# A change to a kernel

A Trainium2 kernel in Tile for eight cores. Each change is traced through the code before it is run; then its result is given, and at the end why.

## The inputs

From the reference program:

~~~python
kernel_name = 'mk_macaron_d1_jaxref_r2_6da5e8'
~~~

The reference program's inputs, by name, type and shape, before any split over the cores:

~~~text
L0_attn_x: bfloat16 [8, 1024, 512]
L0_attn_Wq: bfloat16 [512, 512]
L0_attn_bq: bfloat16 [512]
L0_attn_Wk: bfloat16 [512, 512]
L0_attn_bk: bfloat16 [512]
L0_attn_Wv: bfloat16 [512, 512]
L0_attn_bv: bfloat16 [512]
L0_attn_Wo: bfloat16 [512, 512]
L0_attn_bo: bfloat16 [512]
L0_ffn_w_router: bfloat16 [512, 32]
L0_ffn_w_gate: bfloat16 [32, 512, 512]
L0_ffn_w_up: bfloat16 [32, 512, 512]
L0_ffn_w_down: bfloat16 [32, 512, 512]
~~~

## The kernel

This version passes the check below.

~~~python
import numpy as np
import concourse.bass as bass
import concourse.tile as tile
from concourse import mybir, replica_groups
from concourse.replica_groups import CoreAddress
F32 = mybir.dt.float32
F16 = mybir.dt.float16
BF16 = mybir.dt.bfloat16
I32 = mybir.dt.int32
U32 = mybir.dt.uint32
ALU = mybir.AluOpType
ACT = mybir.ActivationFunctionType
AX = mybir.AxisListType
GROUPS = [list(range(8))]
T, D, E, C = 8192, 512, 32, 320
MS = 108
CS = 3 * MS
EPS = 1e-5
def input_shard_spec():
    ax = ("core_a", "core_b", "hbm")
    return {
        "L0_ffn_w_gate": (ax, None, None),
        "L0_ffn_w_up": (ax, None, None),
        "L0_ffn_w_down": (ax, None, None),
    }
def _consts():
    p = np.arange(128)
    j = np.arange(8)
    c = np.arange(CS)
    slot = (c % MS) * 3 + c // MS
    slot = np.where(slot < C, slot, -1)
    e = np.arange(E)
    f32 = np.concatenate(
        [
            np.tile(e - 64.0, (128, 1)),
            np.tile((e % 4) * 8 * CS + (e // 4) * CS, (128, 1)),
        ],
        1,
    ).astype(np.float32)
    tid1 = np.repeat(j[None, :] * 128 + p[:, None] + 1, E, axis=1)
    tid2 = np.repeat((j // 2)[None, :] * 256 + p[:, None] * 2 + (j % 2)[None, :] + 1, E, axis=1)
    perm = np.where((p[None, :] % 32 < 16) & (p[:, None] == p[None, :] + 16), -1.0, 0.0)
    perm = perm + ((p[None, :] % 32 >= 16) & (p[:, None] == p[None, :] - 16))
    f16 = np.concatenate(
        [
            (p[:, None] < p[None, :]),
            np.ones((128, 128)),
            np.eye(128),
            np.tile(slot, (128, 1)),
            tid1,
            tid2,
            np.tile(e - 64.0, (128, 8)),
            perm,
        ],
        1,
    ).astype(np.float16)
    r, a = p[:32] // 4, p[:32] % 4
    s4 = (a[:, None] == np.arange(4)[None, :]).astype(np.float16)
    sel = np.concatenate([s4, s4 * (1024.0 * r[:, None])], 1).astype(np.float16)
    mask = np.repeat((np.arange(8)[None, :] < np.arange(8)[:, None])[:, :, None], 128, 2)
    inv = 1.0 / 10000.0 ** (np.arange(0, 32, 2, dtype=np.float32) / 32)
    fr = np.arange(1024, dtype=np.float32)[None, :] * inv[:, None]
    ang = np.tile(fr, (8, 1))
    rope = np.stack([np.cos(ang), np.sin(ang)], 1).astype(np.float16)
    return f32, f16, sel, mask.astype(np.float16), rope
def kernel(tc, ins, outs):
    nc = tc.nc
    from contextlib import ExitStack
    x_in = ins["L0_attn_x"]
    xflat = x_in.rearrange("b t d -> (b t) d") if hasattr(x_in, "rearrange") else x_in[:, :, :].rearrange("b t d -> (b t) d")
    out = outs[0]
    pid = nc.partition_id()
    cf32, cf16, csel, cmask, crope = _consts()
    import ml_dtypes
    with ExitStack() as st:
        cp = st.enter_context(tc.tile_pool(name="const", bufs=1))
        wp = st.enter_context(tc.tile_pool(name="wts", bufs=1))
        big = st.enter_context(tc.tile_pool(name="big", bufs=1))
        xpool = st.enter_context(tc.tile_pool(name="xpool", bufs=1))
        lnp = st.enter_context(tc.tile_pool(name="lnp", bufs=3))
        x0 = big.tile([128, 8, D], BF16, name="x0")
        for h in range(2):
            nc.sync.dma_start(
                out=x0[:, 4 * h : 4 * h + 4, :],
                in_=x_in[bass.ds(pid, 1), 512 * h : 512 * h + 512, :].rearrange("b (j p) d -> p (b j) d", p=128),
            )
        kf16 = cp.tile([128, cf16.shape[1]], F16, name="kf16")
        nc.scalar.dma_start(out=kf16[:], in_=nc.inline_tensor(cf16, name="kf16c")[:, :])
        wr = cp.tile([128, 4, E], BF16, name="wr")
        nc.scalar.dma_start(out=wr[:], in_=ins["L0_ffn_w_router"][:, :].rearrange("(k p) e -> p k e", p=128))
        kf32 = cp.tile([128, 64], F32, name="kf32")
        nc.scalar.dma_start(out=kf32[:], in_=nc.inline_tensor(cf32, name="kf32c")[:, :])
        ksel = cp.tile([32, 8], F16, name="ksel")
        nc.scalar.dma_start(out=ksel[:], in_=nc.inline_tensor(csel, name="kselc")[:, :])
        kmask = cp.tile([8, 128], F16, name="kmask")
        nc.sync.dma_start(
            out=kmask[:],
            in_=nc.inline_tensor(cmask, name="kmaskc")[bass.ds(pid, 1), :, :].rearrange("b r p -> (b r) p"),
        )
        U, ones, ident = kf16[:, 0:128], kf16[:, 128:256], kf16[:, 256:384]
        slotc = kf16[:, 384 : 384 + CS]
        tids = [kf16[:, 384 + CS + 256 * i : 384 + CS + 256 * (i + 1)] for i in range(2)]
        o = 384 + CS + 512
        eio = kf16[:, o : o + 256].rearrange("p (j e) -> p j e", e=E)
        perm = kf16[:, o + 256 : o + 384]
        rbase = kf32[:, 32:64].unsqueeze(1).to_broadcast([128, 8, 32])
        wg = wp.tile([128, 4, 4, D], BF16, name="wg")
        wu = wp.tile([128, 4, 4, D], BF16, name="wu")
        wd = wp.tile([128, 4, 4, D], BF16, name="wd")
        def load_expert(a, w, n):
            return nc.sync.dma_start(
                out=w[:, a, :, :], in_=ins[f"L0_ffn_w_{n}"][a, :, :].rearrange("(k p) f -> p k f", p=128)
            )
        for a in range(3):
            for w, n in ((wg, "gate"), (wu, "up"), (wd, "down")):
                load_expert(a, w, n)
        wnat = xpool.tile([128, 4, 4, D], BF16, name="x2")
        identb = cp.tile([128, 128], BF16, name="identb")
        bqk = cp.tile([128, 3, 4], BF16, name="bqk")
        brow = cp.tile([128, 2, D], BF16, name="brow")
        cossin = cp.tile([128, 2, 1024], F16, name="cossin")
        bqkf = cp.tile([128, 3, 4], F32, name="bqkf")
        epst = cp.tile([128, 1], F32, name="epst")
        nc.vector.memset(epst[:], EPS)
        wT = {n: wp.tile([128, 4, D], BF16, name=f"wT{n}") for n in ("q", "k", "v", "o")}
        def wait_for(load, after):
            tc.add_manual_dep(
                load.ins,
                after.ins.name,
                mybir.DependencyInfo(mybir.DependencyClass.Sync, mybir.DependencyReason.DATA),
                reason="stays behind what is more urgent",
            )
        def load_between(after):
            for w, n in ((wg, "gate"), (wu, "up")):
                wait_for(load_expert(3, w, n), after)
        def late_loads(after):
            loads = [load_expert(3, wd, "down")]
            for i, n in enumerate(("q", "k", "v", "o")):
                loads.append(
                    nc.sync.dma_start(
                        out=wnat[:, i, :, :], in_=ins[f"L0_attn_W{n}"][:, :].rearrange("(k p) d -> p k d", p=128)
                    )
                )
            loads.append(
                nc.sync.dma_start(
                    out=identb[:],
                    in_=nc.inline_tensor(np.eye(128).astype(ml_dtypes.bfloat16), name="identbc")[:, :],
                )
            )
            loads.append(nc.sync.dma_start(out=cossin[:], in_=nc.inline_tensor(crope, name="ropec")[:, :, :]))
            loads.append(
                nc.sync.dma_start(out=brow[:, 1, :], in_=ins["L0_attn_bo"][:].unsqueeze(0).to_broadcast([128, D]))
            )
            for i, n in enumerate(("bq", "bk", "bv")):
                loads.append(
                    nc.sync.dma_start(out=bqk[:, i, :], in_=ins[f"L0_attn_{n}"][:].rearrange("(k p) -> p k", p=128))
                )
            for load in loads:
                wait_for(load, after)
        def prep_weights(pp):
            for i, n in enumerate(("v", "k", "q", "o")):
                for kd in range(4):
                    pt = pp.tile([128, D], BF16, name="ptr")
                    for ko in range(4):
                        nc.tensor.transpose(
                            pt[:, 128 * ko : 128 * ko + 128],
                            wnat[:, "qkvo".index(n), ko, 128 * kd : 128 * kd + 128],
                            identb[:],
                        )
                    eng = nc.vector.tensor_copy if kd % 2 else nc.scalar.copy
                    eng(out=wT[n][:, kd, :], in_=pt[:])
            nc.vector.tensor_copy(out=bqkf[:], in_=bqk[:])
        def stats(src, n, rows, tagp):
            st6 = lnp.tile([128, n, 6], F32, name=f"st6{tagp}")
            mv = lnp.tile([128, n, 2], F32, name=f"mv{tagp}")
            for i in range(n):
                nc.vector.bn_stats(out=st6[:rows, i, :], in_=src(i))
            for i in range(n):
                nc.vector.bn_aggr(out=mv[:rows, i, :], in_=st6[:rows, i, :])
            return mv
        def rstd_act(mv, n, rows, tagp):
            y = lnp.tile([128, n], F32, name=f"ly{tagp}")
            nc.scalar.activation(out=y[:rows], in_=mv[:rows, :, 1], func=ACT.Sqrt, bias=epst[:rows, 0:1], scale=1.0)
            nc.vector.reciprocal(out=y[:rows], in_=y[:rows])
            return y
        def rstd_dve(mv, n, rows, tagp):
            v = lnp.tile([128, n], F32, name=f"lv{tagp}")
            y = lnp.tile([128, n], F32, name=f"ly{tagp}")
            t = lnp.tile([128, n], F32, name=f"lt{tagp}")
            w = lnp.tile([128, n], F32, name=f"lw{tagp}")
            nc.vector.tensor_scalar(out=v[:rows], in0=mv[:rows, :, 1], scalar1=EPS, scalar2=None, op0=ALU.add)
            nc.vector.tensor_scalar(
                out=w[:rows], in0=mv[:rows, :, 1], scalar1=EPS, scalar2=-0.5, op0=ALU.add, op1=ALU.mult
            )
            nc.vector.tensor_scalar(
                out=y[:rows].bitcast(I32),
                in0=v[:rows].bitcast(I32),
                scalar1=-0.5,
                scalar2=1597463007.0,
                op0=ALU.mult,
                op1=ALU.add,
            )
            for _ in range(3):
                nc.vector.tensor_tensor(out=t[:rows], in0=y[:rows], in1=y[:rows], op=ALU.mult)
                nc.vector.tensor_tensor(out=t[:rows], in0=t[:rows], in1=w[:rows], op=ALU.mult)
                nc.vector.scalar_tensor_tensor(
                    out=y[:rows], in0=t[:rows], scalar=1.5, in1=y[:rows], op0=ALU.add, op1=ALU.mult
                )
            return y
        def norm_dve(src, dst, n, rows, mv, y):
            for i in range(n):
                nc.vector.tensor_scalar(
                    out=dst(i),
                    in0=src(i),
                    scalar1=mv[:rows, i, 0:1],
                    scalar2=y[:rows, i : i + 1],
                    op0=ALU.subtract,
                    op1=ALU.mult,
                )
        def norm_act(src, dst, n, rows, mv, y, tagp):
            nb = lnp.tile([128, n], F32, name=f"nb{tagp}")
            nc.vector.scalar_tensor_tensor(
                out=nb[:rows], in0=mv[:rows, :, 0], scalar=-1.0, in1=y[:rows], op0=ALU.mult, op1=ALU.mult
            )
            for i in range(n):
                nc.scalar.activation(
                    out=dst(i),
                    in_=src(i),
                    func=ACT.Identity,
                    bias=nb[:rows, i : i + 1],
                    scale=y[:rows, i : i + 1],
                )
        def transpose_tiles(pp, src, n, rows, dst, col):
            for i in range(n):
                pt = pp.tile([128, 4, 128], F16, name="ptr")
                for k in range(4):
                    nc.tensor.transpose(
                        pt[:, k, :rows], src[:rows, i, 128 * k : 128 * k + 128], ident[:rows, :rows]
                    )
                eng = nc.scalar.copy if i % 2 == 0 else nc.vector.tensor_copy
                eng(out=dst[:, :, col(i) : col(i) + rows], in_=pt[:, :, :rows])
        ytab = [nc.dram_tensor(f"ytab{l}", [4 * 8 * CS, D], BF16) for l in range(2)]
        xall = nc.dram_tensor("xall", [T, D], F16)
        mg = st.enter_context(tc.tile_pool(name="mg", bufs=1))
        class Route:
            def __init__(self, l):
                self.l = l
                self.m = mg.tile([128, 8], F32, name="mx")
                self.eq = mg.tile([128, 8, E], F16, name="eq")
                self.idx = mg.tile([128, 8], F16, name="idx")
                self.OH = mg.tile([128, 8, E], F16, name="OH")
                self.cnt = mg.tile([1, E], F16, name="cnt")
                self.call = mg.tile([8, E], F16, name="call")
            def run(self, lg, pc):
                self.lg = lg
                nc.vector.tensor_reduce(out=self.m[:], in_=lg, axis=AX.X, op=ALU.max)
                self.mb = self.m[:].unsqueeze(2).to_broadcast([128, 8, E])
                nc.vector.tensor_tensor(out=self.eq[:], in0=lg, in1=self.mb, op=ALU.is_equal)
                nc.vector.tensor_tensor(out=self.eq[:], in0=self.eq[:], in1=eio, op=ALU.mult)
                nc.vector.tensor_reduce(out=self.idx[:], in_=self.eq[:], axis=AX.X, op=ALU.min)
                nc.vector.tensor_tensor(
                    out=self.OH[:], in0=eio, in1=self.idx[:].unsqueeze(2).to_broadcast([128, 8, E]), op=ALU.is_equal
                )
                for j in range(8):
                    nc.tensor.matmul(
                        pc[0:1, 0:E], lhsT=ones[:, 0:1], rhs=self.OH[:, j, :], start=(j == 0), stop=(j == 7)
                    )
                nc.vector.tensor_copy(out=self.cnt[:], in_=pc[0:1, 0:E])
                gather_small(self.call, self.cnt)
        def gather_small(dst, src):
            with tc.collective(replica_groups=GROUPS, shared_outs=[dst[:]], sems=1) as cc:
                inc = cc.remote_dma_broadcast_einops(
                    dst[:], src[:], remote_sem=cc.sems[0], repeat="R p f -> S (R p) f"
                )
                cc.wait_inc(cc.sems[0], inc, acquire=[dst[:]])
        def moe(l, rt, logits, gather_src, counted, extra, between, tail):
            with ExitStack() as ms:
                sp = ms.enter_context(tc.tile_pool(name=f"m{l}", bufs=1))
                hp = ms.enter_context(tc.tile_pool(name=f"h{l}", bufs=2))
                pp = ms.enter_context(
                    tc.tile_pool(name=f"mp{l}", bufs=2, space=bass.MemoryType.PSUM, reuse_waits="tile")
                )
                def bank(name):
                    return pp.tile([128, 512], F32, name=name)
                if logits is not None:
                    rt.run(logits(sp, pp, bank), bank("up"))
                lg, mb, OH, call = rt.lg, rt.mb, rt.OH, rt.call
                OHf = OH[:].rearrange("p j e -> p (j e)")
                prb = bank("yp")
                pr = prb[:, 0:256]
                nc.tensor.matmul(pr, lhsT=U, rhs=OHf, start=True, stop=False)
                for s in range(1, 8):
                    nc.tensor.matmul(
                        prb[:, s * E : 256], lhsT=ones, rhs=OHf[:, : (8 - s) * E], start=False, stop=False
                    )
                counted(
                    nc.tensor.matmul(
                        pr,
                        lhsT=kmask[:],
                        rhs=call[:].unsqueeze(1).to_broadcast([8, 8, E]),
                        start=False,
                        stop=True,
                    )
                )
                LT = sp.tile([128, 8, E], F16, name=f"LT{l}")
                nc.vector.tensor_tensor(
                    out=LT[:], in0=OH[:], in1=tids[l].rearrange("p (j e) -> p j e", e=E), op=ALU.mult
                )
                t2 = sp.tile([128, 8, E], F32, name=f"t2{l}")
                nc.vector.tensor_tensor(
                    out=t2[:], in0=pr.rearrange("p (j e) -> p j e", e=E), in1=OH[:], op=ALU.mult
                )
                pos = sp.tile([128, 8], F32, name=f"pos{l}")
                nc.vector.tensor_reduce(out=pos[:], in_=t2[:], axis=AX.X, op=ALU.add)
                OP = sp.tile([128, 8, CS], F16, name=f"OP{l}")
                ptab = bank("up")
                for j in range(8):
                    nc.vector.tensor_scalar(
                        out=OP[:, j, :], in0=slotc, scalar1=pos[:, j : j + 1], scalar2=None, op0=ALU.is_equal
                    )
                    nc.tensor.matmul(
                        ptab[0:32, 0:CS], lhsT=LT[:, j, :], rhs=OP[:, j, :], start=(j == 0), stop=(j == 7)
                    )
                tab = sp.tile([32, CS], F16, name=f"tab{l}")
                nc.vector.tensor_copy(out=tab[:], in_=ptab[0:32, 0:CS])
                tin = sp.tile([32, CS], F16, name=f"tin{l}")
                with tc.collective(replica_groups=GROUPS, shared_outs=[tin[:]], sems=1) as cc:
                    inc = cc.remote_dma_broadcast_einops(
                        tin[:], tab[:], remote_sem=cc.sems[0], rearrange="R (S a) f -> S (R a) f"
                    )
                    cc.wait_inc(cc.sems[0], inc, acquire=[tin[:]])
                ind = sp.tile([32, CS], F16, name=f"ind{l}")
                nc.vector.tensor_scalar(out=ind[:], in0=tin[:], scalar1=1.0, scalar2=None, op0=ALU.min)
                pib = bank("yp")
                pidx = pib[:, 0:12].rearrange("p (i a) -> p i a", a=4)
                for i in range(3):
                    cols = slice(i * MS, (i + 1) * MS)
                    nc.tensor.matmul(pidx[:MS, i, :], lhsT=tin[:, cols], rhs=ksel[:, 0:4], start=True, stop=False)
                    nc.tensor.matmul(pidx[:MS, i, :], lhsT=ind[:, cols], rhs=ksel[:, 4:8], start=False, stop=True)
                gi = sp.tile([128, 3, 4], I32, name=f"gi{l}")
                nc.vector.tensor_scalar(
                    out=gi[:MS], in0=pidx[:MS], scalar1=-1.0, scalar2=0.0, op0=ALU.add, op1=ALU.max
                )
                xg = sp.tile([128, 12, D], gather_src.dtype, name=f"xg{l}")
                for a in range(4):
                    for i in range(3):
                        last = nc.gpsimd.indirect_dma_start(
                            out=xg[:MS, 3 * a + i, :],
                            out_offset=None,
                            in_=gather_src,
                            in_offset=bass.IndirectOffsetOnAxis(ap=gi[:MS, i, a : a + 1], axis=0),
                        )
                with tc.issue_after(last.ins):
                    extra(hp, last)
                L = sp.tile([128, 8, E], F32, name=f"L{l}")
                nc.vector.tensor_tensor(out=L[:], in0=lg, in1=mb, op=ALU.subtract)
                gate = mg.tile([128, 8], F32, name="gate")
                acc = sp.tile([128, 8], F32, name=f"acc{l}")
                nc.vector.tensor_scalar(
                    out=acc[:], in0=pos[:], scalar1=float(C), scalar2=0.5, op0=ALU.is_lt, op1=ALU.mult
                )
                nc.vector.tensor_tensor(out=t2[:], in0=OH[:], in1=rbase, op=ALU.mult)
                rowf = sp.tile([128, 8], F32, name=f"rowf{l}")
                nc.vector.tensor_reduce(out=rowf[:], in_=t2[:], axis=AX.X, op=ALU.add)
                posc = sp.tile([128, 8], F32, name=f"posc{l}")
                nc.vector.tensor_scalar(
                    out=posc[:], in0=pos[:], scalar1=float(C - 1), scalar2=None, op0=ALU.min
                )
                nc.vector.tensor_tensor(out=rowf[:], in0=rowf[:], in1=posc[:], op=ALU.add)
                rowi = mg.tile([128, 8], I32, name="rowi")
                nc.vector.tensor_copy(out=rowi[:], in_=rowf[:])
                nc.scalar.activation(out=L[:], in_=L[:], func=ACT.Exp)
                nc.vector.tensor_reduce(out=gate[:], in_=L[:], axis=AX.X, op=ALU.add)
                nc.vector.reciprocal(out=gate[:], in_=gate[:])
                nc.vector.tensor_tensor(out=gate[:], in0=gate[:], in1=acc[:], op=ALU.mult)
                yt = ytab[l][:, :].rearrange("(a r p i) d -> a r p (i d)", a=4, r=8, i=3)
                yv = [yt[a] for a in range(4)]
                arrivals = []
                with tc.collective(replica_groups=GROUPS, shared_outs=list(yv), sems=5) as cc:
                    for a in range(4):
                        if l == 0:
                            xgn = hp.tile([128, 3, D], F16, name="xgn")
                            src = lambda i: xg[:MS, 3 * a + i, :]
                            dst = lambda i: xgn[:MS, i, :]
                            mv = stats(src, 3, MS, "g")
                            y = (rstd_act if a < 2 else rstd_dve)(mv, 3, MS, "g")
                            norm_dve(src, dst, 3, MS, mv, y)
                        else:
                            xgn = xg[:, 3 * a : 3 * a + 3, :]
                        xT = hp.tile([128, 4, CS], F16, name="xT")
                        transpose_tiles(pp, xgn, 3, MS, xT, lambda i: MS * i)
                        for i0, i1 in ((0, 3),) if a < 3 else ((0, 2), (2, 3)):
                            cols = slice(MS * i0, MS * i1)
                            nc_ = MS * (i1 - i0)
                            hT = hp.tile([128, 4, CS], BF16, name="hT")
                            for mf in range(4):
                                gp = bank("gp")
                                up = bank("up")
                                for w, ps in ((wg, gp), (wu, up)):
                                    for k in range(4):
                                        nc.tensor.matmul(
                                            ps[:, 0:nc_],
                                            lhsT=w[:, a, k, 128 * mf : 128 * mf + 128],
                                            rhs=xT[:, k, cols],
                                            start=(k == 0),
                                            stop=(k == 3),
                                        )
                                sg = hp.tile([128, CS], BF16, name="sg")
                                nc.scalar.activation(out=sg[:, 0:nc_], in_=gp[:, 0:nc_], func=ACT.Silu)
                                nc.vector.tensor_tensor(
                                    out=hT[:, mf, 0:nc_], in0=up[:, 0:nc_], in1=sg[:, 0:nc_], op=ALU.mult
                                )
                            yS = hp.tile([128, 3, D], BF16, name="yS")
                            for i in range(i1 - i0):
                                yp = bank("yp")
                                for k in range(4):
                                    lastmm = nc.tensor.matmul(
                                        yp[:MS],
                                        lhsT=hT[:, k, i * MS : (i + 1) * MS],
                                        rhs=wd[:, a, k, :],
                                        start=(k == 0),
                                        stop=(k == 3),
                                    )
                                eng = nc.vector.tensor_copy if i % 2 else nc.scalar.copy
                                lastev = eng(out=yS[:MS, i, :], in_=yp[:MS])
                            ysrc = yS[:MS, 0 : i1 - i0, :].rearrange("p i d -> p (i d)")
                            ydst = yv[a][:, :, D * i0 : D * i1]
                            inc = cc.remote_dma_broadcast_einops(
                                ydst, ysrc, remote_sem=cc.sems[len(arrivals)], repeat="R p f -> S R p f"
                            )
                            arrivals.append((inc, ydst))
                            if a < 3:
                                between(hp, a, lastev)
                    for n, (inc, ydst) in enumerate(arrivals):
                        cc.wait_inc(cc.sems[n], inc, acquire=[ydst])
                with tc.issue_after(lastmm.ins), tc.issue_after(lastev.ins):
                    tail(pp)
            return gate, rowi
        def gather_y(l, gy, rowi, j):
            return nc.gpsimd.indirect_dma_start(
                out=gy[:, j, :],
                out_offset=None,
                in_=ytab[l][:, :],
                in_offset=bass.IndirectOffsetOnAxis(ap=rowi[:, j : j + 1], axis=0),
            )
        x1 = big.tile([128, 8, D], F32, name="x1")
        xn = big.tile([128, 8, D], F16, name="xn")
        def logits0(sp, pp, bank):
            for h in range(2):
                src = lambda i: x0[:, 4 * h + i, :]
                dst = lambda i: xn[:, 4 * h + i, :]
                mv = stats(src, 4, 128, f"a{h}")
                y = rstd_act(mv, 4, 128, f"a{h}")
                if h == 0:
                    norm_act(src, dst, 4, 128, mv, y, "a")
                else:
                    norm_dve(src, dst, 4, 128, mv, y)
            xnT = sp.tile([128, 4, 1024], F16, name="xnT")
            lg = bank("gp")[:, 0:256].rearrange("p (j e) -> p j e", e=E)
            transpose_tiles(pp, xn, 8, 128, xnT, lambda i: 128 * i)
            for j in range(8):
                for k in range(4):
                    nc.tensor.matmul(
                        lg[:, j, :],
                        lhsT=xnT[:, k, 128 * j : 128 * j + 128],
                        rhs=wr[:, k, :],
                        start=(k == 0),
                        stop=(k == 3),
                    )
            return lg
        def add_half_norm(hp, dst, src, js):
            halves = []
            for j in js:
                xh = hp.tile([128, D], F16, name="xh")
                halves.append(
                    nc.gpsimd.tensor_scalar(out=xh[:], in0=xn[:, j, :], scalar1=0.5, scalar2=None, op0=ALU.mult)
                )
                nc.gpsimd.tensor_tensor(out=dst[:, j, :], in0=xh[:], in1=src[:, j, :], op=ALU.add)
            return halves
        def between0(hp, a, after):
            for half in add_half_norm(hp, x1, x0, range(3 * a, min(3 * a + 3, 8))):
                wait_for(half, after)
        def tail0(pp):
            prep_weights(pp)
            dummy = lnp.tile([128, 1], F32, name="dummy")
            nc.scalar.activation(out=dummy[:], in_=epst[:], func=ACT.Sqrt)
        gate, rowi = moe(0, Route(0), logits0, xflat, load_between, lambda hp, i: late_loads(i), between0, tail0)
        gy = mg.tile([128, 8, D], BF16, name="gy")
        xa = big.tile([128, 8, D], F16, name="x0")
        PEO = {mybir.EngineType.PE, mybir.EngineType.Activation}
        xav = xall[:, :].rearrange("(r q p j) d -> q r p (j d)", r=8, q=4, p=128)
        sc = 1.0 / float(np.sqrt(32.0))
        x2 = xpool.tile([128, 8, D], F32, name="x2")
        lgS = big.tile([128, 8, E], F32, name="lgS")
        with ExitStack() as as_:
            ap_ = as_.enter_context(tc.tile_pool(name="att", bufs=1, reuse_waits="tile"))
            wk = as_.enter_context(tc.tile_pool(name="attw", bufs=2, reuse_waits="tile"))
            xaT = ap_.tile([128, 4, 1024], F16, name="xaT")
            qT = ap_.tile([128, 4, 1024], F16, name="qT")
            kT = ap_.tile([128, 4, 1024], F16, name="kT")
            v = ap_.tile([128, 8, D], F16, name="v")
            oT = ap_.tile([128, 4, 1024], F16, name="oT")
            cneg = ap_.tile([128, 1], F32, name="cneg")
            def qk(n, dst, bi, g, h, psm, names, on_dve):
                cs = slice(512 * h, 512 * h + 512)
                pm = psm.tile([128, 512], F32, name=names[0])
                for k in range(4):
                    nc.tensor.matmul(
                        pm[:],
                        lhsT=wT[n][:, k, 128 * g : 128 * g + 128],
                        rhs=xaT[:, k, cs],
                        start=(k == 0),
                        stop=(k == 3),
                    )
                q0 = wk.tile([128, 512], F16, name="q0")
                bias = bqkf[:, bi, g : g + 1]
                if on_dve:
                    nc.vector.tensor_scalar(out=q0[:], in0=pm[:], scalar1=bias, scalar2=None, op0=ALU.add)
                else:
                    nc.scalar.activation(out=q0[:], in_=pm[:], func=ACT.Identity, bias=bias, scale=1.0)
                yield
                pr = psm.tile([128, 512], F32, name=names[1])
                nc.tensor.matmul(pr[:], lhsT=perm, rhs=q0[:], start=True, stop=True)
                ta = wk.tile([128, 512], F16, name="ta")
                tb = wk.tile([128, 512], F16, name="tb")
                nc.gpsimd.tensor_tensor(out=ta[:], in0=q0[:], in1=cossin[:, 0, cs], op=ALU.mult)
                nc.vector.tensor_tensor(out=tb[:], in0=pr[:], in1=cossin[:, 1, cs], op=ALU.mult)
                nc.vector.tensor_tensor(out=dst[:, g, cs], in0=ta[:], in1=tb[:], op=ALU.add)
                yield
            with tc.tile_pool(name="pq1", bufs=2, space=bass.MemoryType.PSUM, reuse_waits="tile") as pp:
                mvs, rss, pms = {}, {}, {}
                for j in range(8):
                    gather_y(0, gy, rowi, j)
                with tc.manual_schedule(engines=PEO | {mybir.EngineType.DVE}):
                    for jj in range(12):
                        if jj < 8:
                            j = jj
                            nc.vector.scalar_tensor_tensor(
                                out=x1[:, j, :],
                                in0=gy[:, j, :],
                                scalar=gate[:, j : j + 1],
                                in1=x1[:, j, :],
                                op0=ALU.mult,
                                op1=ALU.add,
                            )
                            mvs[j] = stats(lambda i: x1[:, j, :], 1, 128, "b")
                            y = rss[j] = lnp.tile([128, 1], F32, name="lyb")
                            nc.scalar.activation(
                                out=y[:], in_=mvs[j][:, :, 1], func=ACT.Sqrt, bias=epst[:, 0:1], scale=1.0
                            )
                        if 1 <= jj < 9:
                            j = jj - 1
                            nc.vector.reciprocal(out=rss[j][:], in_=rss[j][:])
                            norm_act(
                                lambda i: x1[:, j, :], lambda i: xa[:, j, :], 1, 128, mvs[j], rss[j], "b"
                            )
                        if 2 <= jj < 10:
                            j = jj - 2
                            transpose_tiles(pp, xa[:, j : j + 1, :], 1, 128, xaT, lambda i: 128 * j)
                        if 3 <= jj < 11:
                            j = jj - 3
                            pms[j] = pm = pp.tile([128, 512], F32, name="pm")
                            for k in range(4):
                                nc.tensor.matmul(
                                    pm[:],
                                    lhsT=xaT[:, k, 128 * j : 128 * j + 128],
                                    rhs=wT["v"][:, k, :],
                                    start=(k == 0),
                                    stop=(k == 3),
                                )
                        if jj >= 4:
                            j = jj - 4
                            (nc.scalar.copy if j % 2 else nc.vector.tensor_copy)(out=v[:, j, :], in_=pms[j][:])
                for u in [("k", kT, 1, 0, 0), ("k", kT, 1, 0, 1), ("q", qT, 0, 0, 0), ("q", qT, 0, 0, 1)]:
                    for _ in qk(*u, pp, ("pm", "pr"), False):
                        pass
                m4 = ap_.tile([128, 4], F32, name="m4")
                for hd in range(4):
                    ps = pp.tile([128, 512], F32, name="smp")
                    nc.tensor.matmul(
                        ps[:],
                        lhsT=qT[32 * hd : 32 * hd + 32, 0, 0:1024:8],
                        rhs=kT[32 * hd : 32 * hd + 32, 0, 0:1024:2],
                        start=True,
                        stop=True,
                        tile_position=(32 * hd, 0),
                    )
                    nc.vector.tensor_reduce(out=m4[:, hd : hd + 1], in_=ps[:], axis=AX.X, op=ALU.max)
                m1 = ap_.tile([128, 1], F32, name="m1")
                nc.vector.tensor_reduce(out=m1[:], in_=m4[:], axis=AX.X, op=ALU.add)
                m1h = ap_.tile([128, 1], F16, name="m1h")
                nc.vector.tensor_scalar(out=m1h[:], in0=m1[:], scalar1=-1.35 * sc / 512.0, scalar2=None, op0=ALU.mult)
                pcn = pp.tile([128, 512], F32, name="smp")
                nc.tensor.matmul(pcn[:, 0:1], lhsT=ones, rhs=m1h[:], start=True, stop=True)
                nc.vector.tensor_copy(out=cneg[:], in_=pcn[:, 0:1])
                for j in range(8):
                    nc.gpsimd.tensor_tensor(out=x1[:, j, :], in0=x1[:, j, :], in1=brow[:, 1, :], op=ALU.add)
            xnT2 = ap_.tile([128, 4, 256], F16, name="xnT2")
            smax = ap_.tile([128, 16], F32, name="smax")
            smin = ap_.tile([128, 16], F32, name="smin")
            def send_xn(qc):
                with tc.collective(replica_groups=GROUPS, shared_outs=[xav[qc]], sems=1) as cc:
                    inc = cc.remote_dma_broadcast_einops(
                        xav[qc],
                        xn[:, 2 * qc : 2 * qc + 2, :].rearrange("p j d -> p (j d)"),
                        remote_sem=cc.sems[0],
                        repeat="R p f -> S R p f",
                    )
                    cc.wait_inc(cc.sems[0], inc, acquire=[xav[qc]])
            def token_tail(pss, psm, qc):
                js = (2 * qc, 2 * qc + 1)
                for j in js:
                    if qc == 3 and j == js[1]:
                        po = pss.tile([128, 2, 2, 256], F32, name="s2")[:].rearrange("p a b c -> p (a b c)")[:, 0:D]
                    else:
                        po = psm.tile([128, D], F32, name="misc")[:]
                    for g in range(4):
                        nc.tensor.matmul(
                            po,
                            lhsT=oT[:, g, 128 * j : 128 * j + 128],
                            rhs=wT["o"][:, g, :],
                            start=(g == 0),
                            stop=(g == 3),
                        )
                        yield
                    nc.vector.tensor_tensor(out=x2[:, j, :], in0=x1[:, j, :], in1=po, op=ALU.add)
                src = lambda i: x2[:, js[i], :]
                mv = stats(src, 2, 128, "c")
                y = (rstd_act if qc == 3 else rstd_dve)(mv, 2, 128, "c")
                norm_dve(src, lambda i: xn[:, js[i], :], 2, 128, mv, y)
                if qc == 3:
                    return
                send_xn(qc)
                for _ in range(3):
                    yield
                for _ in token_logits(psm, qc):
                    yield
            def token_logits(psm, qc):
                js = (2 * qc, 2 * qc + 1)
                pt = psm.tile([128, 4, 2, 128], F16, name="misc")
                for i, j in enumerate(js):
                    for k in range(4):
                        nc.tensor.transpose(pt[:, k, i, :], xn[:, j, 128 * k : 128 * k + 128], ident)
                nc.vector.tensor_copy(out=xnT2[:].rearrange("p k (i c) -> p k i c", i=2), in_=pt[:])
                yield
                yield
                pl = psm.tile([128, 2, E], F32, name="misc")
                for i, j in enumerate(js):
                    for k in range(4):
                        nc.tensor.matmul(
                            pl[:, i, :],
                            lhsT=xnT2[:, k, 128 * i : 128 * i + 128],
                            rhs=wr[:, k, :],
                            start=(k == 0),
                            stop=(k == 3),
                        )
                nc.vector.tensor_copy(out=lgS[:, js[0] : js[1] + 1, :], in_=pl[:])
                if qc < 3:
                    add_half_norm(wk, x2, x2, js)
                yield
            zero = ap_.tile([128, 1], F32, name="zero")
            nc.vector.memset(zero[:], 0.0)
            fl = ap_.tile([128, 4], F32, name="fl")
            flh = ap_.tile([128, 1], F16, name="flh")
            fls = ap_.tile([1, 1], F16, name="fls")
            fla = ap_.tile([1, 8], F16, name="fla")
            fli = ap_.tile([1, 1], I32, name="fli")
            def extremes(avs, u):
                nc.vector.tensor_reduce(out=smax[:, u : u + 1], in_=avs[:, 1, :], axis=AX.X, op=ALU.max)
                nc.vector.tensor_reduce(out=smin[:, u : u + 1], in_=avs[:, 1, :], axis=AX.X, op=ALU.min)
            def send_flag(psm):
                nc.vector.tensor_reduce(out=fl[:, 0:1], in_=smax[:], axis=AX.X, op=ALU.max)
                nc.vector.tensor_reduce(out=fl[:, 1:2], in_=smin[:], axis=AX.X, op=ALU.min)
                nc.vector.tensor_scalar(out=fl[:, 2:3], in0=fl[:, 0:1], scalar1=1e33, scalar2=None, op0=ALU.is_lt)
                nc.vector.scalar_tensor_tensor(
                    out=flh[:], in0=fl[:, 1:2], scalar=1e-32, in1=fl[:, 2:3], op0=ALU.is_gt, op1=ALU.mult
                )
                pf = psm.tile([128, 512], F32, name="av")
                nc.tensor.matmul(pf[0:1, 0:1], lhsT=ones[:, 0:1], rhs=flh[:], start=True, stop=True)
                nc.vector.tensor_copy(out=fls[:], in_=pf[0:1, 0:1])
                with tc.collective(replica_groups=GROUPS, shared_outs=[fla[:]], sems=1) as cc:
                    inc = cc.remote_dma_broadcast_einops(
                        fla[:], fls[:], remote_sem=cc.sems[0], repeat="R p f -> S p (R f)"
                    )
                    cc.wait_inc(cc.sems[0], inc, acquire=[fla[:]])
                with nc.allow_low_precision(reason="counts up to 1024"):
                    nc.vector.tensor_reduce(out=fli[:], in_=fla[:], axis=AX.X, op=ALU.add)
            def row_maxima(pss, psa, pP):
                mx = pP.tile([128, 16], F32, name="rmx", bufs=1)
                mT = pP.tile([128, 4, 1024], BF16, name="rmT", bufs=1)
                mw = pP.tile([128, 4, 128], BF16, name="rmw", bufs=1)
                nc.vector.memset(mw[:], 0.0)
                warm = psa.tile([128, 512], F32, name="av")
                for _ in range(8):
                    nc.tensor.matmul(warm[:], lhsT=ones, rhs=kT[:, 0, 0:512], start=True, stop=True)
                for j in range(8):
                    for h in range(16):
                        g, r0 = h // 4, 32 * (h % 4)
                        s2 = pss.tile([128, 2, 2, 256], F32, name="s2")
                        sf = s2[:].rearrange("p a b c -> p (a b c)")
                        for kh in range(2):
                            nc.tensor.matmul(
                                sf[:, 512 * kh : 512 * kh + 512],
                                lhsT=qT[r0 : r0 + 32, g, 128 * j : 128 * j + 128],
                                rhs=kT[r0 : r0 + 32, g, 512 * kh : 512 * kh + 512],
                                start=True,
                                stop=True,
                                tile_position=(r0, 0),
                            )
                        nc.vector.tensor_reduce(out=mx[:, h : h + 1], in_=sf, axis=AX.X, op=ALU.max)
                    nc.vector.tensor_scalar(
                        out=mw[:, :, 0:128:32],
                        in0=mx[:].rearrange("p (g h) -> p g h", h=4),
                        scalar1=-1.0,
                        scalar2=None,
                        op0=ALU.mult,
                    )
                    pt = psa.tile([128, 4, 128], BF16, name="misc")
                    for g in range(4):
                        nc.tensor.transpose(pt[:, g, :], mw[:, g, :], identb[:])
                    nc.vector.tensor_copy(out=mT[:, :, 128 * j : 128 * j + 128], in_=pt[:])
                return mT
            def attend(exact):
                with tc.tile_pool(name=f"ps1{exact}", bufs=3, space=bass.MemoryType.PSUM, reuse_waits="tile") as pss, tc.tile_pool(
                    name=f"ps2{exact}", bufs=1, space=bass.MemoryType.PSUM, reuse_waits="tile"
                ) as psa, tc.tile_pool(name=f"pP{exact}", bufs=2 if exact else 5, reuse_waits="tile") as pP:
                    steps = [(qc, g, kp) for g in range(4) for qc in range(2) for kp in range(4)]
                    steps += [(qc, g, kp) for qc in (2, 3) for g in range(4) for kp in range(4)]
                    P_of, av_of = {}, {}
                    mT = row_maxima(pss, psa, pP) if exact else None
                    def scores(n):
                        qc, g, kp = steps[n]
                        cs = slice(256 * qc, 256 * qc + 256)
                        sl = [pss.tile([128, 2, 2, 256], F32, name="s2") for _ in range(2)]
                        for kk in range(2):
                            kt = 2 * kp + kk
                            for hd in range(4):
                                r0 = 32 * hd
                                nc.tensor.matmul(
                                    sl[hd // 2][:, hd % 2, kk, :],
                                    lhsT=kT[r0 : r0 + 32, g, 128 * kt : 128 * kt + 128],
                                    rhs=qT[r0 : r0 + 32, g, cs],
                                    start=True,
                                    stop=not exact,
                                    tile_position=(r0, 0),
                                )
                                if exact:
                                    nc.tensor.matmul(
                                        sl[hd // 2][:, hd % 2, kk, :],
                                        lhsT=ones[r0 : r0 + 1, :],
                                        rhs=mT[r0 : r0 + 1, g, cs],
                                        start=False,
                                        stop=True,
                                        tile_position=(r0, 0),
                                    )
                        P_of[n] = []
                        for s in sl:
                            P = pP.tile([128, 2, 2, 256], BF16, name="P")
                            nc.scalar.activation(out=P[:], in_=s[:], func=ACT.Exp, bias=(zero if exact else cneg)[:, 0:1], scale=sc)
                            P_of[n].append(P)
                    def accum(n):
                        qc, g, kp = steps[n]
                        cs = slice(256 * qc, 256 * qc + 256)
                        if kp == 0:
                            av_of[g] = psa.tile([128, 2, 256], F32, name="av")
                        av = av_of[g]
                        P = P_of.pop(n)
                        for w in range(2):
                            for kk in range(2):
                                kt = 2 * kp + kk
                                for hd in range(4):
                                    r0 = 32 * hd
                                    hc = 128 * g + r0
                                    nc.tensor.matmul(
                                        av[r0 : r0 + 32, w, :],
                                        lhsT=v[:, kt, hc : hc + 32] if w == 0 else ones[:, 0:32],
                                        rhs=P[hd // 2][:, hd % 2, kk, :],
                                        start=(w == 0 and kt == 0),
                                        stop=(w == 1 and kt == 7),
                                        tile_position=(0, r0),
                                    )
                        if kp == 3:
                            avs = wk.tile([128, 2, 256], F32, name="avs")
                            nc.vector.tensor_copy(out=avs[:], in_=av[:])
                            u = 4 * qc + g
                            last = u == 15
                            if last:
                                extremes(avs, u)
                                if not exact:
                                    send_flag(psa)
                            for h in range(2 if last else 1):
                                w = 128 if last else 256
                                hs = slice(w * h, w * h + w)
                                rc = wk.tile([128, w], F32, name=f"rc{w}")
                                nc.vector.reciprocal(out=rc[:], in_=avs[:, 1, hs])
                                nc.vector.tensor_tensor(out=rc[:], in0=avs[:, 0, hs], in1=rc[:], op=ALU.mult)
                                nc.vector.tensor_scalar(
                                    out=oT[:, g, 256 * qc + w * h : 256 * qc + w * h + w],
                                    in0=rc[:],
                                    scalar1=bqkf[:, 2, g : g + 1],
                                    scalar2=None,
                                    op0=ALU.add,
                                )
                            if not last:
                                extremes(avs, u)
                    with tc.manual_schedule(engines=PEO):
                        fill = []
                        if not exact:
                            for g in range(1, 4):
                                for u in (("k", kT, 1, g, 0), ("k", kT, 1, g, 1), ("q", qT, 0, g, 0)):
                                    fill.append(qk(*u, psa, ("misc", "misc"), True))
                                fill.append(iter((None, None)))
                            for g in range(1, 4):
                                fill.append(qk("q", qT, 0, g, 1, psa, ("misc", "misc"), True))
                        def piece():
                            while fill:
                                if next(fill[0], fill) is not fill:
                                    return
                                fill.pop(0)
                        scores(0)
                        for n in range(len(steps)):
                            if n + 1 < len(steps):
                                scores(n + 1)
                            accum(n)
                            for _ in range(1 if n < 46 else 2):
                                piece()
                            if n == 31:
                                assert not fill
                                fill = [iter((None, None)), token_tail(pss, psa, 0), token_tail(pss, psa, 1)]
                            if n == 47:
                                fill.append(token_tail(pss, psa, 2))
                        assert not fill
                        for _ in token_tail(pss, psa, 3):
                            pass
            rt = Route(1)
            attend(False)
            good = nc.values_load(fli[0:1, 0:1], min_val=0, max_val=1024)
            with tc.If(good < 1024):
                attend(True)
            dummy = lnp.tile([128, 1], F32, name="dummy")
            nc.scalar.activation(out=dummy[:], in_=epst[:], func=ACT.Silu)
            with tc.tile_pool(name="prt", bufs=1, space=bass.MemoryType.PSUM, reuse_waits="tile") as pp:
                for _ in token_logits(pp, 3):
                    pass
                pc = pp.tile([128, 512], F32, name="prt")
                rt.run(lgS[:], pc)
            send_xn(3)
            add_half_norm(wk, x2, x2, (6, 7))
        fo = big.tile([128, 8, D], BF16, name="x0")
        gate, rowi = moe(1, rt, None, xall[:, :], lambda i: None, lambda hp, i: None, lambda hp, a, i: None, lambda pp: None)
        gy = mg.tile([128, 8, D], BF16, name="gy")
        lands = [wp.tile([128, 2, 8, D], BF16, name=n) for n in ("wg", "wu", "wd")]
        halves = [wp.tile([128, 4, D], BF16, name=f"wT{n}") for n in ("q", "k")]
        def slot(r, j):
            if r < 7:
                return lands[(r - 1) // 2][:, (r - 1) % 2, j, :]
            return halves[j // 4][:, j % 4, :]
        node = lambda arm, r: replica_groups.logical_to_physical_core_id(
            arm.logical - arm.logical % 8 + r, arm.node_id_4
        )
        shared = [t[:] for t in lands + halves]
        def combine(j):
            gather_y(1, gy, rowi, j)
            nc.vector.scalar_tensor_tensor(
                out=fo[:, j, :],
                in0=gy[:, j, :],
                scalar=gate[:, j : j + 1],
                in1=x2[:, j, :],
                op0=ALU.mult,
                op1=ALU.add,
            )
        with tc.collective(replica_groups=GROUPS, shared_outs=shared, sems=8) as cc:
            def send(j):
                for arm in tc.SwitchCoreId([mybir.EngineType.Pool], n=128):
                    r = arm.logical % 8
                    masks = [replica_groups.get_dma_mask_from_physical(node(arm, s), node(arm, 0)) for s in range(8)]
                    dst = CoreAddress.from_physical(node(arm, 0))
                    if r:
                        cc.remote_dma(
                            slot(r, j),
                            fo[:, j, :],
                            remote_sem=cc.sems[j],
                            pid=dst.pnc,
                            routing_id=dst.rid,
                            dma_engine_mask=masks[r],
                        )
                    else:
                        if j == 0:
                            cc.wait_entry_barrier(synchronizes=shared)
                        cc.wait_inc(
                            cc.sems[j],
                            sum(bin(x).count("1") for x in masks[1:]),
                            acquire=[slot(s, j) for s in range(1, 8)],
                        )
            with tc.manual_schedule(engines={mybir.EngineType.Pool}):
                for j in range(8):
                    combine(j)
                    if j >= 3:
                        send(j - 3)
                for j in range(5, 8):
                    send(j)
        with tc.If(pid == 0):
            order = [(0, j) for j in range(4)]
            for j in range(8):
                order += [(r, j) for r in range(1, 8)]
                if j < 4:
                    order.append((0, 4 + j))
            for n, (r, j) in enumerate(order):
                (nc.sync, nc.scalar)[n % 2].dma_start(
                    out=out[r, 128 * j : 128 * j + 128, :], in_=fo[:, j, :] if r == 0 else slot(r, j)
                )
~~~

## The check

Each version is built for the chip and then run in the instruction-level simulator with its race detector on. The run must end, and the outputs must be finite and agree with the reference within bounds. A version can fail by a data race, a semaphore race, a deadlock, NaN or inf, wrong values, a read of memory that it has not written, or a refusal by the build. The simulator fills memory that was never written with NaN and refuses most reads of bytes that still belong to an earlier tile. Tile gives a tile its slot at its first write; tiles of one tag take their slots in the order in which the code first writes them, while other ready work may be reordered; a deadlock over slots is found when the kernel is built.

## Change 1, to the kernel above

~~~diff
--- before.py
+++ after.py
@@ -512,6 +512,8 @@
                         start=(k == 0),
                         stop=(k == 3),
                     )
+                    if k == 1:
+                        yield
                 q0 = wk.tile([128, 512], F16, name="q0")
                 bias = bqkf[:, bi, g : g + 1]
                 if on_dve:
@@ -622,7 +624,8 @@
                             start=(g == 0),
                             stop=(g == 3),
                         )
-                        yield
+                        if g % 2:
+                            yield
                     nc.vector.tensor_tensor(out=x2[:, j, :], in0=x1[:, j, :], in1=po, op=ALU.add)
                 src = lambda i: x2[:, js[i], :]
                 mv = stats(src, 2, 128, "c")
@@ -809,7 +812,6 @@
                             for g in range(1, 4):
                                 for u in (("k", kT, 1, g, 0), ("k", kT, 1, g, 1), ("q", qT, 0, g, 0)):
                                     fill.append(qk(*u, psa, ("misc", "misc"), True))
-                                fill.append(iter((None, None)))
                             for g in range(1, 4):
                                 fill.append(qk("q", qT, 0, g, 1, psa, ("misc", "misc"), True))
                         def piece():
@@ -822,14 +824,15 @@
                             if n + 1 < len(steps):
                                 scores(n + 1)
                             accum(n)
-                            for _ in range(1 if n < 46 else 2):
+                            piece()
+                            if n in (0, 8, 16) or n > 58:
                                 piece()
                             if n == 31:
-                                assert not fill
-                                fill = [iter((None, None)), token_tail(pss, psa, 0), token_tail(pss, psa, 1)]
+                                fill += [iter((None, None)), token_tail(pss, psa, 0), token_tail(pss, psa, 1)]
                             if n == 47:
-                                fill.append(token_tail(pss, psa, 2))
-                        assert not fill
+                                fill += [token_tail(pss, psa, 2)]
+                        while fill:
+                            piece()
                         for _ in token_tail(pss, psa, 3):
                             pass
             rt = Route(1)
~~~

### Trace

**Step 1. The diff, hunk by hunk.**
- `qk`: a `yield` after the matmul with `k == 1`. The open accumulation in `pm` (tag `misc` inside `attend`, one slot) now spans a yield.
- `token_tail`: yields only after `g` = 1 and 3, with `po` in `misc` or `s2`.
- `attend`, fill list: `fill.append(iter((None, None)))` is removed for each of g = 1, 2, 3.
- `attend`, loop: one `piece()` per step, with a second at n in (0, 8, 16) and n > 58.
- n == 31: the assert goes and `fill +=` replaces the assignment. n == 47: the same append, as a list. After the loop: `while fill: piece()`.
No semaphore, shape or pool size changes. What moves is the position of `qk` writes to `kT` and `qT` relative to the `scores` reads, and the position of the `token_tail` work.

**Step 2. What one piece does.** `if next(fill[0], fill) is not fill: return` runs the head generator to one yield. An exhausted head is popped and the next generator is advanced in the same call, so an exhausted generator costs no piece. A `qk` now has three yields:
- piece 1: matmuls k = 0, 1;
- piece 2: matmuls k = 2, 3 and the write of `q0`;
- piece 3: the `perm` matmul, `ta`, `tb`, and the write `out=dst[:, g, cs]`.
The destination is written only in piece 3. Before the change it was written in piece 2 of 2.

**Step 3. PSUM with the new yield.** Does holding `pm` across a yield collide in `misc`? Only the head of `fill` advances, and it is popped only when exhausted, so no other generator takes `misc` meanwhile. Banks: `s2` takes 2 × 1024 × 4 / ... that is, 2·2·256·4 = 4096 bytes, two banks, times 3 slots = 6; `av` takes 1 and `misc` 1, for 8. Matmuls of `scores` and `accum` between the halves land in `s2` and `av`. The Trainium skill says `first_mm` clears bits of the bank holding the output only, so the partial sum in `misc` keeps its bits. Closed by `name=names[0]` being `misc`, which `scores` and `accum` never name.

**Step 4. When group g = 1 is needed.** `steps` begins `for g in range(4) for qc in range(2) for kp in range(4)`. Steps 0–7 are g = 0, 8–15 g = 1, 16–23 g = 2, 24–31 g = 3. Step 8 is (qc, g, kp) = (0, 1, 0). Loop body order is `scores(n + 1)`, `accum(n)`, `piece()`. So `scores(8)` is written out in iteration n = 7, ahead of that iteration's piece. It reads `kT[.., 1, 0:256]` (kt = 0, 1) and `qT[r0 : r0 + 32, 1, 0:256]`.

**Step 5. Pieces done by then.** Iteration 0 gives 2, iterations 1 to 6 give 1 each: 8 pieces. The head of the list for g = 1 is k half 0, k half 1, q half 0.
- pieces 1–3: k half 0, with `kT[:, 1, 0:512]` written;
- pieces 4–6: k half 1, with `kT[:, 1, 512:1024]` written;
- pieces 7–8: q half 0 through `q0` only.
Piece 9, which writes `qT[:, 1, 0:512]`, runs at the end of n = 7, after `scores(8)`. Is there another writer? Before `attend`, the explicit list is `("k", kT, 1, 0, 0)`, `("k", kT, 1, 0, 1)`, `("q", qT, 0, 0, 0)`, `("q", qT, 0, 0, 1)`, all with g = 0. So nothing has written `qT[:, 1, :]` when `scores(8)` reads it.

For comparison, the old code had two real pieces per generator: q half 0 finished at piece 6, iteration n = 5, two iterations ahead.

**Step 6. Could reordering rescue the read?** Dependencies are drawn from access history in traced order. The read is traced first, so the later write is held behind it as write-after-read; no edge makes the read wait for it. PE is also under `tc.manual_schedule(engines=PEO)`, in the written order: the `perm` matmul of piece 9 stands behind the `scores(8)` matmuls on PE. The read of unwritten bytes therefore holds on every schedule.

**Step 7. The later groups.** `scores(16)` at n = 15: iterations 0–14 give 15 + 2 (n = 0, 8) = 17 pieces; g = 2 needs 18. Short by one again, in `qT[:, 2, 0:256]`. `scores(24)` at n = 23: 23 + 3 = 26 pieces against 27. Short by one again. Each group misses its q write by one piece.

**Step 8. Remaining counts.** Total `qk` pieces: 12 × 3 = 36. Through n = 31: 32 + 3 = 35, so one is left, the final write of `qT[:, 3, 512:1024]`. It runs at n = 32, and its first reader is `scores(44)` at n = 43. `fill +=` keeps it, so that suspicion closes. Token tails take 4 + 3 + 3 = 10 pieces each. After n = 31: 1 + 2 + 20 = 23; 16 are spent through n = 47, leaving 7 + 10 = 17; n = 48–63 offers 11 + 10 = 21. All drain. `oT` for qc = 0, 1 is complete at n = 31 and for qc = 2 at n = 47, before each tail is appended.

**Step 9. What the bad read shows as.** `qT` has its slot from the g = 0 write, so the build sees a placed tile and an ordinary region. The bytes of g = 1 in it were never written under this tile; they are either fresh NaN filling or leftovers of the closed `m0`/`h0` pools, whose placement is not printed. Could the fallback hide it? Bad sums would reach `smax`/`smin`, and `good < 1024` could run `attend(True)` with a complete `qT`. That would repair values only, and comes long after the matmul has read the unwritten bytes.

**Step 10. Forecast.** The one fault is certain: the `scores(8)` matmul takes `qT[:, 1, 0:256]` before its only writer, with the same miss at steps 16 and 24. PSUM, slots and list draining hold. The expected first failure is a read of memory never written or still holding another tile's data; NaN on the way would be its second face.

Verdict before the run: it reads memory that it has not written, or goes out of bounds (chance of passing: 3 in 100).

### Result

The version read memory that it had not written, or went out of bounds.

~~~text
concourse.bass_interp.WorkerFailure: Worker process crashed during simulation: 1 (exit code 1), 2 (exit code 1), 3 (exit code 1), 4 (exit code 1), 5 (exit code 1), 6 (exit code 1), 7 (exit code 1), 8 (exit code 1)
Worker 1 raised RuntimeError: Attempt to read data for sbuf tensor qT_1083 (id: 127) accessed memory that's potentially conflicting with
- OP0_329 (line 315, id: 45)
(The other workers' errors are in this exception's `raised`, and on stderr.)
~~~

## Trying a fix

Steps 5 and 7 found it: `scores(8)` reads `qT_1083` (id 127) with 8 pieces done of 9; `OP0_329` (line 315, id 45) is the `OP` tile of `moe(0)` whose bytes lie there. One more early piece also supplies the misses at steps 16 and 24.

~~~diff
--- before.py
+++ after.py
@@ -826,5 +826,5 @@
                             accum(n)
                             piece()
-                            if n in (0, 8, 16) or n > 58:
+                            if n in (0, 1, 8, 16) or n > 58:
                                 piece()
                             if n == 31:
~~~

Pieces before `scores(8)`, `scores(16)` and `scores(24)` become 7 + 2 = 9, 15 + 3 = 18 and 23 + 4 = 27, exactly what each group needs. All 36 `qk` pieces end by n = 31, and the tails still drain. No tile or bank is added. The margin is one iteration, but a late write now only makes the read wait. The remaining risk is a second fault in the split accumulation or the tails that the crash hid. Chance of passing: 91 in 100.

The patched version passed the check.

The run confirms that the extra piece at n = 1 removes the refused read and shows no second fault; the patched version was not run on a chip. The patch cures the order and leaves the added yields in place. It gives up one more single-piece step. The counts 9, 18 and 27 meet each need with no piece to spare. The split accumulation and the tails were never tested alone.

## Why change 1 failed

The deciding rule is Tile's: it draws dependencies in the order in which the code issues accesses, so a write traced later cannot feed an earlier read. Before the change, two pieces per `qk` put each q write ahead of its first read: a group took 6 pieces, and its `fill.append(iter((None, None)))` spacer only filled the group out to the 8 steps. The refusal comes from the checker, but a chip would be harmed too (not run): the matmul would take leftovers as queries, and the values would be wrong unless the sums happened to start `attend(True)`.

The trace in hindsight. The forecast was right. Step 5 decided it, and the recounts in steps 7 and 8 hold. The result bears on step 9's open choice between fresh filling and leftovers: the refusal names an earlier tile of the closed `m0` pool. That step rested on unprinted placement and said so. The misses at steps 16 and 24 were never reached in the failing run; the patched version has neither.

To carry over. When a generator used as filler work gains a yield, recount the piece that does its final write against the iteration that first reads it, for every group, remembering that the scores of step n + 1 are issued before iteration n's piece.
